# A change to a kernel

A Trainium2 kernel in Tile for eight cores. Each change is traced through the code before it is run; then its result is given, and at the end why.

## The kernel

This version passes the check below.

~~~python
from contextlib import ExitStack
import ml_dtypes
import numpy as np
import concourse.bass as bass
import concourse.tile as tile
from concourse import mybir
F32 = mybir.dt.float32
BF = mybir.dt.bfloat16
ACT = mybir.ActivationFunctionType
ALU = mybir.AluOpType
AX = mybir.AxisListType
P = 128
NT = 8
NE = 8
EPS = 1e-5
def input_shard_spec():
    return {"L0_attn_x": (("core_a", "core_b", "hbm"), None, None)}
def _dft_tables():
    n = 512
    t = np.arange(256)[:, None].astype(np.float64)
    f = np.arange(256)[None, :].astype(np.float64)
    ang = 2 * np.pi * t * f / n
    alt = (-1.0) ** np.arange(256)
    fa = np.cos(ang)
    fb = -np.sin(ang)
    fb[:, 0] = alt
    fwd = np.concatenate([fa, fb], axis=1)
    ia = 2.0 / n * np.cos(ang)
    ia[:, 0] = 1.0 / n
    ib = -2.0 / n * np.sin(ang)
    ib[:, 0] = alt / n
    inv = np.concatenate([ia, ib], axis=1).T
    fwd2 = fwd.reshape(128, 2, 512)
    fwdk = fwd[:128].reshape(128, 1, 512)
    inv2 = inv.reshape(4, 128, 128, 2).transpose(1, 0, 3, 2)
    return (
        np.concatenate([fwd2.reshape(128, -1), fwdk.reshape(128, -1), inv2.reshape(128, -1)], axis=1)
        .astype(ml_dtypes.bfloat16)
    )
def kernel(tc: tile.TileContext, ins: dict, outs: list) -> None:
    nc = tc.nc
    dft_d = nc.inline_tensor(_dft_tables(), name="dfttab")
    hs_np = np.zeros((P, 16), np.float32)
    hs_np[np.arange(P), np.arange(P) // 8] = 1.0
    cst_d = nc.inline_tensor(np.concatenate([np.eye(P), hs_np], axis=1).astype(ml_dtypes.bfloat16), name="csttab")
    kd = nc.dram_tensor("kd", [2, P, 512], BF)
    with ExitStack() as ctx:
        const = ctx.enter_context(tc.tile_pool(name="const", bufs=1))
        work = ctx.enter_context(tc.tile_pool(name="work", bufs=2))
        big = ctx.enter_context(tc.tile_pool(name="big", bufs=1))
        hpool = ctx.enter_context(tc.tile_pool(name="hp", bufs=3))
        pup = ctx.enter_context(tc.tile_pool(name="pup", bufs=3, space=bass.MemoryType.PSUM))
        pdn = ctx.enter_context(tc.tile_pool(name="pdn", bufs=2, space=bass.MemoryType.PSUM))
        pms = ctx.enter_context(tc.tile_pool(name="pms", bufs=3, space=bass.MemoryType.PSUM))
        x_sb = const.tile([P, NT, P], BF, name="x_sb")
        xr = ins["L0_attn_x"][:, :, :].rearrange("b (p k) d -> p b (k d)", k=2)
        xsv = x_sb[:].rearrange("p (b k) d -> p b (k d)", k=2)
        nc.sync.dma_start(out=xsv[:, 0:2], in_=xr[:, 0:2])
        cst = const.tile([P, P + 16], BF, name="cst")
        nc.scalar.dma_start(out=cst[:], in_=cst_d[:, :])
        identb = cst[:, 0:P]
        hsum = cst[:, P:P + 16]
        wg0 = const.tile([P, NE], BF, name="wg0")
        wq = const.tile([P, P], BF, name="wq")
        wdn = const.tile([P, 32], BF, name="wdn")
        wup = const.tile([32, 256], BF, name="wup")
        wout = const.tile([P, P], BF, name="wout")
        win0 = const.tile([P, NE, 512], BF, tag="w0a", name="win0")
        wou0 = const.tile([P, NE, 4, P], BF, tag="w0b", name="wou0")
        win1 = const.tile([P, NE, 512], BF, name="win1")
        wou1 = const.tile([P, NE, 4, P], BF, name="wou1")
        def load_experts(eng, lo, hi, win, wou, wi_d, wo_d):
            eng.dma_start(out=win[:, lo:hi], in_=wi_d[lo:hi].rearrange("e d m -> d e m"))
            eng.dma_start(
                out=wou[:, lo:hi].rearrange("p e c d -> p e (c d)"),
                in_=wo_d[lo:hi].rearrange("e (p c) d -> p e (c d)", c=4),
            )
        brw = const.tile([16, 512], BF, name="brw")
        NR = 13
        rows = const.tile([NR, P], BF, name="rows")
        nc.vector.memset(rows[:], 0.0)
        nc.scalar.dma_start(out=brw[0:8], in_=ins["L0_ffn_b_in"][:, :])
        load_experts(nc.scalar, 0, 1, win0, wou0, ins["L0_ffn_W_in"], ins["L0_ffn_W_out"])
        nc.sync.dma_start(out=xsv[:, 2:4], in_=xr[:, 2:4])
        nc.sync.dma_start(out=wdn[:], in_=ins["L0_attn_Wdown"][:, :])
        nc.sync.dma_start(out=wup[:], in_=ins["L0_attn_Wup"][:, :])
        nc.sync.dma_start(out=rows[12:13, 0:32], in_=ins["L0_attn_bdown"][None, :])
        nc.sync.dma_start(out=rows[8:9], in_=ins["L0_attn_bq"][None, :])
        nc.sync.dma_start(out=wq[:], in_=ins["L0_attn_Wq"][:, :])
        nc.sync.dma_start(out=wg0[:], in_=ins["L0_ffn_W_gate"][:, :])
        nc.scalar.dma_start(out=brw[8:16], in_=ins["L1_ffn_b1"][:, :])
        nc.scalar.dma_start(out=rows[0:8], in_=ins["L1_ffn_gate_w"][:, :])
        nc.scalar.dma_start(out=rows[10:11], in_=ins["L1_attn_gamma"][None, :])
        nc.scalar.dma_start(out=rows[11:12], in_=ins["L1_attn_beta"][None, :])
        bvr = const.tile([1, 256], BF, name="bvr")
        nc.sync.dma_start(out=bvr[:], in_=ins["L0_attn_bup"][None, :])
        load_experts(nc.sync, 1, 2, win0, wou0, ins["L0_ffn_W_in"], ins["L0_ffn_W_out"])
        for e in (2, 4, 6):
            load_experts(nc.sync, e, e + 2, win0, wou0, ins["L0_ffn_W_in"], ins["L0_ffn_W_out"])
        nc.sync.dma_start(out=wout[:], in_=ins["L0_attn_Wout"][:, :])
        bo0 = const.tile([9, P], BF, name="bo0")
        nc.sync.dma_start(out=bo0[0:8], in_=ins["L0_ffn_b_out"][:, :])
        nc.sync.dma_start(out=bo0[8:9], in_=ins["L0_attn_bout"][None, :])
        def late_loads():
            nc.sync.dma_start(out=bo1[0:8], in_=ins["L1_ffn_b2"][:, :])
            nc.sync.dma_start(out=bo1[8:9], in_=ins["L1_attn_b_out"][None, :])
            nc.sync.dma_start(out=kk[:, 0], in_=ins["L1_attn_k0"][0])
            nc.sync.dma_start(out=kk[:, 1], in_=ins["L1_attn_k1"][0])
            nc.sync.dma_start(out=wi1[:], in_=ins["L1_attn_W_in"][:, :])
            nc.sync.dma_start(out=bi1[:], in_=ins["L1_attn_b_in"][None, :])
            nc.sync.dma_start(out=wo1[:], in_=ins["L1_attn_W_out"][:, :])
            nc.sync.dma_start(out=dft[:], in_=dft_d[:, :])
            for q in range(4):
                load_experts(nc.sync, 2 * q, 2 * q + 2, win1, wou1, ins["L1_ffn_w1"], ins["L1_ffn_w2"])
        bo1 = const.tile([9, P], BF, name="bo1")
        kk = const.tile([P, 2, P], BF, name="kk")
        wi1 = const.tile([P, 384], BF, name="wi1")
        bi1 = const.tile([1, 384], BF, name="bi1")
        wo1 = const.tile([P, P], BF, name="wo1")
        dft = const.tile([P, 2560], BF, name="dft")
        fwd = dft[:, 0:1024].rearrange("p (k f) -> p k f", k=2)
        fwdk = dft[:, 1024:1536]
        inv = dft[:, 1536:2560].rearrange("p (m k t) -> p m k t", m=4, k=2)
        identf = const.tile([P, P], F32, name="identf_s")
        nc.vector.tensor_copy(identf[:], identb)
        ones = const.tile([1, P], BF, name="ones")
        nc.vector.memset(ones[:], 1.0)
        negh = const.tile([P, NT], F32, name="negh")
        nc.gpsimd.memset(negh[:], -0.5)
        def psm(shape, dt=F32):
            return pms.tile(shape, dt, tag="ms", name="ms")
        def rstd(var_ap, n, tag):
            r = work.tile([P, n], F32, tag="rstd" + tag, name="rstd")
            ve = work.tile([P, n], F32, tag="ve" + tag, name="ve")
            nc.vector.tensor_scalar(ve[:], var_ap, EPS, None, ALU.add)
            nc.gpsimd.tensor_tensor(r[:], ve[:], negh[:, 0:n], ALU.pow)
            return r
        def layernorm(src, tag):
            st = work.tile([P, 4, 6], F32, tag="st" + tag, name="st")
            mv = work.tile([P, 4, 2], F32, tag="mv" + tag, name="mv")
            for t in range(4):
                nc.vector.bn_stats(st[:, t], src[:, t])
                nc.vector.bn_aggr(mv[:, t], st[:, t])
            r = rstd(mv[:, :, 1], 4, tag)
            xn = big.tile([P, 4, P], F32, tag="xn" + tag, name="xn", bufs=2)
            for t in range(4):
                nc.vector.tensor_scalar(xn[:, t], src[:, t], mv[:, t, 0:1], r[:, t:t + 1], ALU.subtract, ALU.mult)
            return xn, mv, r
        def transpose_hilo(xn, tag):
            pt = psm([P, 4, P])
            for t in range(4):
                nc.tensor.transpose(pt[:, t], xn[:, t], identf[:])
            hi = big.tile([P, 4 * P], BF, tag="hi" + tag, name="hi", bufs=2)
            lo = big.tile([P, 4 * P], BF, tag="lo" + tag, name="lo", bufs=2)
            nc.scalar.copy(hi[:], pt[:].rearrange("p a b -> p (a b)"))
            nc.vector.tensor_tensor(lo[:], pt[:].rearrange("p a b -> p (a b)"), hi[:], ALU.subtract)
            return hi, lo
        def gate(hi, lo, wg, tag):
            pl = psm([P, 4, NE])
            for t in range(4):
                sl = slice(t * P, (t + 1) * P)
                nc.tensor.matmul(pl[:, t], hi[:, sl], wg, start=True, stop=False)
                nc.tensor.matmul(pl[:, t], lo[:, sl], wg, start=False, stop=True)
            lg = work.tile([P, 4, NE], F32, tag="lg" + tag, name="lg")
            nc.vector.tensor_copy(lg[:], pl[:])
            m8 = work.tile([P, 4, 8], F32, tag="m8" + tag, name="m8")
            for t in range(4):
                nc.vector.max(m8[:, t], lg[:, t])
            df = work.tile([P, 4], F32, tag="df" + tag, name="df")
            nc.vector.tensor_tensor(df[:], m8[:, :, 0], m8[:, :, 1], ALU.subtract)
            th = work.tile([P, 4], F32, tag="th" + tag, name="th")
            nc.scalar.activation(th[:], df[:], ACT.Tanh, scale=0.5)
            w2 = work.tile([P, 4], F32, tag="w2" + tag, name="w2")
            nc.vector.tensor_scalar(w2[:], th[:], -0.5, 0.5, ALU.mult, ALU.add)
            eq = work.tile([P, 4, NE], F32, tag="eq" + tag, name="eq")
            ge = work.tile([P, 4, NE], F32, tag="ge" + tag, name="ge")
            b8 = lambda ap: ap.unsqueeze(2).to_broadcast([P, 4, NE])
            nc.vector.tensor_tensor(eq[:], lg[:], b8(m8[:, :, 0]), ALU.is_equal)
            nc.vector.tensor_tensor(ge[:], lg[:], b8(m8[:, :, 1]), ALU.is_ge)
            nc.vector.tensor_tensor(eq[:], eq[:], b8(th[:]), ALU.mult)
            nc.vector.tensor_tensor(ge[:], ge[:], b8(w2[:]), ALU.mult)
            c = work.tile([P, 4, 9], F32, tag="c" + tag, name="c")
            nc.vector.memset(c[:, :, 8:9], 1.0)
            nc.vector.tensor_tensor(c[:, :, 0:8], eq[:], ge[:], ALU.add)
            pc = psm([9, 4, P])
            for t in range(4):
                nc.tensor.transpose(pc[:, t], c[:, t], identf[:])
            cT = work.tile([9, 4 * P], BF, tag="cT" + tag, name="cT")
            nc.scalar.copy(cT[:], pc[:].rearrange("p a b -> p (a b)"))
            return c, cT
        def expert(st, e, win, wou, layer):
            hi, c = st["hi"], st["c"]
            h = hpool.tile([P, 4, 512], BF, tag="h", name="h")
            wv = win[:, e].rearrange("d (m c) -> d c m", c=4)
            for ch in range(4):
                pu = pup.tile([P, 512], F32, tag="up", name="pu")
                nc.tensor.matmul(pu[:], wv[:, ch], hi[:], start=True, stop=True)
                nc.scalar.activation(h[:, ch], pu[:], ACT.Gelu, bias=bcol[:, ch, 8 * layer + e:8 * layer + e + 1])
            py = pdn.tile([P, 4, P], F32, tag="dn", name="py")
            for t in range(4):
                for ch in range(4):
                    nc.tensor.matmul(py[:, t], h[:, ch, t * P:(t + 1) * P], wou[:, e, ch], start=(ch == 0), stop=(ch == 3))
            if layer == 1 and e == NE - 1:
                pre = big.tile([P, 4, P], F32, tag="pre", name="pre")
                nc.vector.tensor_tensor(pre[:], st["acc"], st["att"][:], ALU.add)
                for t in range(4):
                    nc.vector.scalar_tensor_tensor(st["out"][:, t], py[:, t], c[:, t, e:e + 1], pre[:, t], ALU.mult, ALU.add)
                return
            z = work.tile([P, 4, P], BF, tag="z", name="z", bufs=3)
            nc.vector.tensor_tensor(z[:], py[:], c[:, :, e:e + 1].to_broadcast([P, 4, P]), ALU.mult)
            nacc = big.tile([P, 4, P], F32, tag="acc", name="acc", bufs=4)
            nc.gpsimd.tensor_tensor(nacc[:], st["acc"], z[:], ALU.add)
            st["acc"] = nacc[:]
        pbc = psm([P, 4, 16], BF)
        bcol = const.tile([P, 4, 16], F32, name="bcol")
        bv4 = brw[:].rearrange("e (m c) -> e c m", c=4)
        for ch in range(4):
            nc.tensor.transpose(pbc[:, ch], bv4[:, ch], identb[0:16, 0:16])
        nc.vector.tensor_copy(bcol[:], pbc[:])
        pr = psm([P, NR], BF)
        nc.tensor.transpose(pr[:, 0:NR], rows[:], identb[0:NR, 0:NR])
        cols = const.tile([P, NR], F32, name="cols")
        nc.vector.tensor_copy(cols[:], pr[:])
        wg1 = const.tile([P, NE], BF, name="wg1")
        nc.vector.tensor_copy(wg1[:], pr[:, 0:8])
        beta_b = const.tile([P, 1], BF, name="beta_b")
        nc.vector.tensor_copy(beta_b[:], pr[:, 11:12])
        kbias = const.tile([P, 1], F32, name="kbias")
        wupk = const.tile([32, P], BF, name="wupk")
        wupv = const.tile([32, P], BF, name="wupv")
        bvp = const.tile([1, P], BF, name="bvp")
        bkp = const.tile([1, P], BF, name="bkp")
        nc.vector.tensor_copy(bkp[:].rearrange("l (d h) -> l d h", d=8), bvr[:].rearrange("l (h two d) -> l two d h", two=2, d=8)[:, 0])
        nc.vector.tensor_copy(wupk[:].rearrange("l (d h) -> l d h", d=8), wup[:].rearrange("l (h two d) -> l two d h", two=2, d=8)[:, 0])
        nc.vector.tensor_copy(wupv[:].rearrange("l (d h) -> l d h", d=8), wup[:].rearrange("l (h two d) -> l two d h", two=2, d=8)[:, 1])
        nc.vector.tensor_copy(bvp[:].rearrange("l (d h) -> l d h", d=8), bvr[:].rearrange("l (h two d) -> l two d h", two=2, d=8)[:, 1])
        pkb = psm([P, 1])
        nc.tensor.matmul(pkb[:], bkp[:], ones[:, 0:1], start=True, stop=True)
        nc.vector.tensor_copy(kbias[:], pkb[:])
        S0 = [dict(), dict()]
        S1 = [dict(), dict()]
        def ln0(hf):
            xh = x_sb[:, 4 * hf:4 * hf + 4]
            xn, mv, r = layernorm(xh, "a")
            hi, lo = transpose_hilo(xn, "a")
            S0[hf].update(xh=xh, hi=hi, lo=lo, acc=xh)
        def gate0(hf):
            st = S0[hf]
            st["c"], st["cT"] = gate(st["hi"], st["lo"], wg0[:], "a")
        def proj_k(hf):
            hi = S0[hf]["hi"]
            pl = psm([32, 512])
            nc.tensor.matmul(pl[:], wdn[:], hi[:], start=True, stop=True)
            latT = work.tile([32, 512], BF, tag="latT", name="latT")
            nc.scalar.activation(latT[:], pl[:], ACT.Identity, bias=cols[0:32, 12:13])
            pk = psm([P, 512])
            nc.tensor.matmul(pk[:], wupk[:], latT[:], start=True, stop=True)
            kT = work.tile([P, 512], BF, tag="kT", name="kT")
            nc.scalar.activation(kT[:], pk[:], ACT.Identity, bias=kbias[:])
            nc.sync.dma_start(out=kd[hf], in_=kT[:])
            ks = []
            for g in range(0, 16, 4):
                kg = big.tile([P, 4, 512], BF, tag="ks", name="ks", bufs=5)
                ks.append(kg)
                base = kd[hf, g:g + 4]
                src = bass.AP(base.tensor, base.offset, [[0, 16], [16 * 512, 8], [1, 4 * 512]])
                nc.sync.dma_start(out=kg[:].rearrange("p g t -> p (g t)"), in_=src)
            S0[hf].update(ks=ks, latT=latT)
        def proj_qv(hf):
            hi, latT = S0[hf]["hi"], S0[hf]["latT"]
            pq = psm([P, 512])
            nc.tensor.matmul(pq[:], wq[:], hi[:], start=True, stop=True)
            qT = work.tile([P, 512], BF, tag="qT", name="qT")
            nc.scalar.activation(qT[:], pq[:], ACT.Identity, bias=cols[:, 8:9])
            pv = psm([P, 4, P])
            for t in range(4):
                nc.tensor.matmul(pv[:, t], latT[:, t * P:(t + 1) * P], wupv[:], start=True, stop=False)
                nc.tensor.matmul(pv[:, t], ones[:], bvp[:], start=False, stop=True)
            vt = work.tile([P, 4, P], BF, tag="vt", name="vt")
            nc.scalar.copy(vt[:], pv[:])
            S0[hf].update(qT=qT, vt=vt)
        def scores(hf):
            ks, qT = S0[hf]["ks"], S0[hf]["qT"]
            for kg in ks:
                nc.vector.tensor_tensor(kg[:], kg[:], qT[:].unsqueeze(1).to_broadcast([P, 4, 512]), ALU.mult)
            sc = work.tile([P, 4, 16, 16], F32, tag="sc", name="sc", bufs=1)
            for t2 in range(2):
                ps = psm([P, 2, 16, 16])
                for tt in range(2):
                    t = 2 * t2 + tt
                    for g in range(16):
                        nc.tensor.matmul(ps[:, tt, g], ks[g // 4][:, g % 4, t * P:(t + 1) * P], hsum, start=True, stop=True)
                psv = ps[:].rearrange("p t g h -> p t h g")
                mx = work.tile([P, 2, 16], F32, tag="mx", name="mx")
                nc.vector.tensor_reduce(mx[:], psv, AX.X, ALU.max)
                nc.vector.tensor_tensor(sc[:, 2 * t2:2 * t2 + 2], psv, mx[:].unsqueeze(3).to_broadcast([P, 2, 16, 16]), ALU.subtract)
            ex = work.tile([P, 4, 16, 16], BF, tag="ex", name="ex")
            nc.scalar.activation(ex[:], sc[:], ACT.Exp, scale=float(1.0 / np.sqrt(8.0)))
            sm = work.tile([P, 4, 16], F32, tag="sm", name="sm")
            nc.vector.tensor_reduce(sm[:], ex[:], AX.X, ALU.add)
            rc = work.tile([P, 4, 16], F32, tag="rc", name="rc")
            nc.vector.reciprocal(rc[:], sm[:])
            S0[hf].update(ex=ex, rc=rc)
        def attend(hf):
            ex, rc, vt, cT = (S0[hf][k] for k in ("ex", "rc", "vt", "cT"))
            t4 = work.tile([P, 4, P, 4], BF, tag="t4", name="t4", bufs=1)
            for t in range(4):
                pd = big.tile([P, 16, 8, 16], BF, tag="pd", name="pd", bufs=2)
                nc.vector.tensor_tensor(
                    pd[:],
                    ex[:, t].unsqueeze(2).to_broadcast([P, 16, 8, 16]),
                    vt[:, t].rearrange("p (d g) -> p d g", g=16).unsqueeze(1).to_broadcast([P, 16, 8, 16]),
                    ALU.mult,
                )
                pf = pd[:].rearrange("p h d g -> p (h d) g")
                t8 = work.tile([P, P, 8], BF, tag="t8", name="t8")
                nc.vector.tensor_tensor(t8[:], pf[:, :, 0:8], pf[:, :, 8:16], ALU.add)
                nc.vector.tensor_tensor(t4[:, t], t8[:, :, 0:4], t8[:, :, 4:8], ALU.add)
            t4 = t4[:].rearrange("p t c g -> p (t c) g")
            t2_ = work.tile([P, 512, 2], BF, tag="t2", name="t2", bufs=1)
            nc.vector.tensor_tensor(t2_[:], t4[:, :, 0:2], t4[:, :, 2:4], ALU.add)
            t1_ = work.tile([P, 512], F32, tag="t1", name="t1", bufs=1)
            nc.vector.tensor_tensor(t1_[:], t2_[:, :, 0], t2_[:, :, 1], ALU.add)
            ob = work.tile([P, 4, P], BF, tag="ob", name="ob")
            nc.vector.tensor_tensor(
                ob[:].rearrange("p t (h d) -> p (t h) d", d=8),
                t1_[:].rearrange("p (a d) -> p a d", d=8),
                rc[:].rearrange("p t h -> p (t h)").unsqueeze(2).to_broadcast([P, 64, 8]),
                ALU.mult,
            )
            po = psm([P, 4, P], BF)
            for t in range(4):
                nc.tensor.transpose(po[:, t], ob[:, t], identb)
            oT = work.tile([P, 512], BF, tag="oT", name="oT")
            nc.scalar.copy(oT[:], po[:].rearrange("p a b -> p (a b)"))
            pa = psm([P, 4, P])
            for t in range(4):
                sl = slice(t * P, (t + 1) * P)
                nc.tensor.matmul(pa[:, t], cT[:, sl], bo0[:], start=True, stop=False)
                nc.tensor.matmul(pa[:, t], oT[:, sl], wout[:], start=False, stop=True)
            att_o = big.tile([P, 4, P], F32, tag="att_o", name="att_o", bufs=2)
            nc.scalar.copy(att_o[:], pa[:])
            S0[hf]["att"] = att_o
        def finish0(hf):
            x1 = big.tile([P, 4, P], F32, tag="x1", name="x1", bufs=2)
            nc.vector.tensor_tensor(x1[:], S0[hf]["att"][:], S0[hf]["acc"], ALU.add)
            S1[hf]["x1"] = x1
        def moe0(hf, lo, hi):
            for e in range(lo, hi):
                expert(S0[hf], e, win0, wou0, 0)
        def moe1(hf, lo, hi):
            for e in range(lo, hi):
                expert(S1[hf], e, win1, wou1, 1)
        wig = const.tile([P, 384], BF, name="wig")
        brow = const.tile([1, 384], BF, name="brow")
        bb = const.tile([P, 384], F32, name="bb")
        CT = const.tile([P, 2, 4, 2, P], BF, name="CT")
        def setup1():
            nc.vector.tensor_scalar(wig[:], wi1[:], cols[:, 10:11], None, ALU.mult)
            pb = psm([1, 384])
            nc.tensor.matmul(pb[:], beta_b[:], wi1[:], start=True, stop=True)
            nc.vector.tensor_tensor(brow[:], pb[:], bi1[:], ALU.add)
            pbb = psm([P, 384])
            nc.tensor.matmul(pbb[:], ones[:], brow[:], start=True, stop=True)
            nc.scalar.copy(bb[:], pbb[:])
            for i in range(2):
                pk = psm([P, P], BF)
                nc.tensor.transpose(pk[:], kk[:, i], identb)
                kT_ = work.tile([P, P], BF, tag="kTt", name="kTt")
                nc.scalar.copy(kT_[:], pk[:])
                pf = psm([P, 4, P])
                for m in range(4):
                    nc.tensor.matmul(pf[:, m], fwdk[:, m * P:(m + 1) * P], kT_[:], start=True, stop=True)
                nc.scalar.copy(CT[:, i, 0], pf[:, 0:2])
                nc.scalar.copy(CT[:, i, 3], pf[:, 0:2])
                nc.scalar.copy(CT[:, i, 2], pf[:, 2:4])
                nc.vector.tensor_scalar(CT[:, i, 1], pf[:, 2:4], -1.0, None, ALU.mult)
                nc.vector.tensor_copy(CT[0:1, i, 3, 0], pf[0:1, 2])
                nc.vector.memset(CT[0:1, i, 1, 0], 0.0)
                nc.vector.memset(CT[0:1, i, 2, 0], 0.0)
        def conv(src, i):
            ab = work.tile([P, 4, 256], BF, tag="cab", name="cab")
            for m2 in range(2):
                pf = psm([P, 2, 256])
                for mm in range(2):
                    m = 2 * m2 + mm
                    for k in range(2):
                        nc.tensor.matmul(pf[:, mm], fwd[:, k, m * P:(m + 1) * P], src[:, k], start=(k == 0), stop=(k == 1))
                nc.scalar.copy(ab[:, 2 * m2:2 * m2 + 2], pf[:])
            y = work.tile([P, 4, 256], BF, tag="cy", name="cy")
            t1 = work.tile([P, 2, 256], BF, tag="ct1", name="ct1")
            v4 = lambda ap: ap.rearrange("p k (b d) -> p k b d", b=2)
            cb = lambda j: CT[:, i, j].unsqueeze(2).to_broadcast([P, 2, 2, P])
            for o, (ja, jb) in enumerate(((0, 1), (2, 3))):
                yo = y[:, 2 * o:2 * o + 2]
                nc.vector.tensor_tensor(v4(yo), v4(ab[:, 0:2]), cb(ja), ALU.mult)
                nc.vector.tensor_tensor(v4(t1[:]), v4(ab[:, 2:4]), cb(jb), ALU.mult)
                nc.vector.tensor_tensor(yo, yo, t1[:], ALU.add)
            po = psm([P, 2, 256])
            for k in range(2):
                for m in range(4):
                    nc.tensor.matmul(po[:, k], inv[:, m, k], y[:, m], start=(m == 0), stop=(m == 3))
            return po
        every = [const.tile([P, 8, 512], BF, tag="w0" + "ab"[i], name="every%d" % i) for i in range(2)]
        mine = const.tile([P, 2, 4, P], BF, name="mine")
        ov = outs[0][:, :, :].rearrange("(r b) (p k) d -> p r b (k d)", r=8, k=2)
        S1[0]["out"], S1[1]["out"] = mine[:, 0], mine[:, 1]
        coll = tc.collective(replica_groups=[list(range(8))], shared_outs=[every[0][:], every[1][:]], sems=2)
        cc = coll.__enter__()
        def ln1(hf):
            x1 = S1[hf]["x1"]
            xn, mv, r1 = layernorm(x1, "b")
            hi, lo = transpose_hilo(xn, "b")
            S1[hf].update(hi=hi, lo=lo, mv=mv, r1=r1)
            xs = big.tile([P, 4, P], F32, tag="xs", name="xs", bufs=2)
            nc.gpsimd.tensor_tensor(xs[:], x1[:], xn[:], ALU.add)
            S1[hf]["acc"] = xs[:]
        def gate1(hf):
            st = S1[hf]
            st["c"], st["cT"] = gate(st["hi"], st["lo"], wg1[:], "b")
        def proj1(hf):
            hi, mv, r1 = (S1[hf][k] for k in ("hi", "mv", "r1"))
            v2 = work.tile([P, 4], F32, tag="v2", name="v2")
            nc.vector.tensor_tensor(v2[:], r1[:], r1[:], ALU.mult)
            nc.vector.tensor_tensor(v2[:], v2[:], mv[:, :, 1], ALU.mult)
            r2 = rstd(v2[:], 4, "b2")
            pj = big.tile([P, 3, 2, 2, P], BF, tag="pj", name="pj", bufs=2)
            for t in range(4):
                pp = psm([P, 384])
                nc.tensor.matmul(pp[:], hi[:, t * P:(t + 1) * P], wig[:], start=True, stop=True)
                nc.vector.scalar_tensor_tensor(pj[:, :, t % 2, t // 2], pp[:].rearrange("p (w d) -> p w d", w=3), r2[:, t:t + 1], bb[:].rearrange("p (w d) -> p w d", w=3), ALU.mult, ALU.add)
            S1[hf]["pj"] = pj
        def conv1(hf):
            pj = S1[hf]["pj"]
            f2 = lambda w: pj[:, w].rearrange("p k b d -> p k (b d)")
            y1 = conv(f2(0), 0)
            z1 = work.tile([P, 2, 256], BF, tag="z1", name="z1")
            nc.vector.tensor_tensor(z1[:], y1[:], f2(1), ALU.mult)
            S1[hf].update(z1=z1, f2=f2)
        def conv2(hf):
            z1, f2, cT = (S1[hf][k] for k in ("z1", "f2", "cT"))
            y2 = conv(z1[:], 1)
            z2 = work.tile([P, 2, 256], BF, tag="z2", name="z2")
            nc.vector.tensor_tensor(z2[:], y2[:], f2(2), ALU.mult)
            pz = psm([P, 4, P], BF)
            for t in range(4):
                nc.tensor.transpose(pz[:, t], z2[:, t % 2, (t // 2) * P:(t // 2 + 1) * P], identb)
            zT = work.tile([P, 512], BF, tag="zT", name="zT")
            nc.scalar.copy(zT[:], pz[:].rearrange("p a b -> p (a b)"))
            pa = psm([P, 4, P])
            for t in range(4):
                sl = slice(t * P, (t + 1) * P)
                nc.tensor.matmul(pa[:, t], cT[:, sl], bo1[:], start=True, stop=False)
                nc.tensor.matmul(pa[:, t], zT[:, sl], wo1[:], start=False, stop=True)
            accB = big.tile([P, 4, P], F32, tag="accB", name="accB", bufs=2)
            nc.scalar.copy(accB[:], pa[:])
            S1[hf]["att"] = accB
        def emit(hf):
            cc.remote_dma_broadcast_einops(every[hf][:], mine[:, hf].rearrange("p t d -> p (t d)"), remote_sem=cc.sems[hf], repeat="R p f -> S p R f")
            cc.wait_inc(cc.sems[hf], 16, acquire=[every[hf][:]])
            for b in range(2):
                for r2_ in range(2):
                    eng = nc.sync if r2_ else nc.scalar
                    eng.dma_start(out=ov[:, 4 * r2_:4 * r2_ + 4, 2 * hf + b], in_=every[hf][:, 4 * r2_:4 * r2_ + 4].rearrange("p r (b f) -> p r b f", b=2)[:, :, b])
        ln0(0)
        proj_k(0)
        gate0(0)
        moe0(0, 0, 1)
        proj_qv(0)
        ln0(1)
        proj_k(1)
        moe0(0, 1, 3)
        gate0(1)
        proj_qv(1)
        moe0(0, 3, 4)
        late_loads()
        scores(0)
        moe0(0, 4, 8)
        attend(0)
        moe0(1, 0, 3)
        finish0(0)
        scores(1)
        setup1()
        ln1(0)
        gate1(0)
        moe0(1, 3, 6)
        attend(1)
        proj1(0)
        moe0(1, 6, 8)
        finish0(1)
        moe1(0, 0, 3)
        ln1(1)
        gate1(1)
        conv1(0)
        moe1(0, 3, 6)
        proj1(1)
        conv2(0)
        moe1(0, 6, 8)
        emit(0)
        moe1(1, 0, 2)
        conv1(1)
        moe1(1, 2, 4)
        conv2(1)
        moe1(1, 4, 8)
        emit(1)
        coll.__exit__(None, None, None)
~~~

## The check

Each version is built for the chip and then run in the instruction-level simulator with its race detector on. The run must end, and the outputs must be finite and agree with the reference within bounds. A version can fail by a data race, a semaphore race, a deadlock, NaN or inf, wrong values, a read of memory that it has not written, or a refusal by the build. The simulator fills memory that was never written with NaN and refuses most reads of bytes that still belong to an earlier tile. Tile gives a tile its slot at its first write; tiles of one tag take their slots in the order in which the code first writes them, while other ready work may be reordered; a deadlock over slots is found when the kernel is built. The race detector takes semaphore waits and drains, with what follows from them, as order. Queue order serves between TensorE's matmuls and transposes, except in the row-tile case below; on another engine it does not order a compute instruction's write after an earlier compute instruction's read, whatever the distance. It also counts as data races, when nothing orders them, two engines on one PSUM bank and 32-partition quadrant, reads included; two matmuls from different row tiles of one tiling mode into one bank and quadrant; and two Pool instructions in which different Q7 cores both read or both write the same 16 partitions, the cores being counted from each operand's start partition. A wait on an engine's compute instruction covers its earlier compute instructions. Most reads of SBUF or PSUM bytes last written under another tensor's name are refused, padding included.

## Change 1, to the kernel above

~~~diff
--- before.py
+++ after.py
@@ -76,34 +76,38 @@
                 in_=wo_d[lo:hi].rearrange("e (p c) d -> p e (c d)", c=4),
             )
         brw = const.tile([16, 512], BF, name="brw")
-        NR = 13
-        rows = const.tile([NR, P], BF, name="rows")
+        rows = const.tile([3, P], BF, name="rows")
+        rowsb = const.tile([10, P], BF, name="rowsb")
+        bvp = const.tile([1, P], BF, name="bvp")
         nc.vector.memset(rows[:], 0.0)
+        bup_p = ins["L0_attn_bup"].rearrange("(h two d) -> two d h", two=2, d=8)
         nc.scalar.dma_start(out=brw[0:8], in_=ins["L0_ffn_b_in"][:, :])
+        nc.sync.dma_start(out=xsv[:, 2:4], in_=xr[:, 2:4])
+        nc.gpsimd.dma_start(out=brw[8:16], in_=ins["L1_ffn_b1"][:, :])
         load_experts(nc.scalar, 0, 1, win0, wou0, ins["L0_ffn_W_in"], ins["L0_ffn_W_out"])
-        nc.sync.dma_start(out=xsv[:, 2:4], in_=xr[:, 2:4])
         nc.sync.dma_start(out=wdn[:], in_=ins["L0_attn_Wdown"][:, :])
+        nc.sync.dma_start(out=rows[0:1, 0:32], in_=ins["L0_attn_bdown"][None, :])
         nc.sync.dma_start(out=wup[:], in_=ins["L0_attn_Wup"][:, :])
-        nc.sync.dma_start(out=rows[12:13, 0:32], in_=ins["L0_attn_bdown"][None, :])
-        nc.sync.dma_start(out=rows[8:9], in_=ins["L0_attn_bq"][None, :])
+        nc.gpsimd.dma_start(out=rows[2:3].rearrange("o (d h) -> o d h", d=8), in_=bup_p[0:1])
+        nc.sync.dma_start(out=wg0[:], in_=ins["L0_ffn_W_gate"][:, :])
+        nc.sync.dma_start(out=rows[1:2], in_=ins["L0_attn_bq"][None, :])
         nc.sync.dma_start(out=wq[:], in_=ins["L0_attn_Wq"][:, :])
-        nc.sync.dma_start(out=wg0[:], in_=ins["L0_ffn_W_gate"][:, :])
-        nc.scalar.dma_start(out=brw[8:16], in_=ins["L1_ffn_b1"][:, :])
-        nc.scalar.dma_start(out=rows[0:8], in_=ins["L1_ffn_gate_w"][:, :])
-        nc.scalar.dma_start(out=rows[10:11], in_=ins["L1_attn_gamma"][None, :])
-        nc.scalar.dma_start(out=rows[11:12], in_=ins["L1_attn_beta"][None, :])
-        bvr = const.tile([1, 256], BF, name="bvr")
-        nc.sync.dma_start(out=bvr[:], in_=ins["L0_attn_bup"][None, :])
+        nc.gpsimd.dma_start(out=bvp[:].rearrange("o (d h) -> o d h", d=8), in_=bup_p[1:2])
         load_experts(nc.sync, 1, 2, win0, wou0, ins["L0_ffn_W_in"], ins["L0_ffn_W_out"])
         for e in (2, 4, 6):
             load_experts(nc.sync, e, e + 2, win0, wou0, ins["L0_ffn_W_in"], ins["L0_ffn_W_out"])
         nc.sync.dma_start(out=wout[:], in_=ins["L0_attn_Wout"][:, :])
-        bo0 = const.tile([9, P], BF, name="bo0")
-        nc.sync.dma_start(out=bo0[0:8], in_=ins["L0_ffn_b_out"][:, :])
-        nc.sync.dma_start(out=bo0[8:9], in_=ins["L0_attn_bout"][None, :])
+        bo0 = const.tile([P, P], BF, name="bo0")
+        bo1 = const.tile([P, P], BF, name="bo1")
+        def load_bo(bo, experts, mixer):
+            for t in range(4):
+                nc.sync.dma_start(out=bo[32 * t:32 * t + 8], in_=experts[:, :])
+                nc.sync.dma_start(out=bo[32 * t + 8:32 * t + 9], in_=mixer[None, :])
         def late_loads():
-            nc.sync.dma_start(out=bo1[0:8], in_=ins["L1_ffn_b2"][:, :])
-            nc.sync.dma_start(out=bo1[8:9], in_=ins["L1_attn_b_out"][None, :])
+            load_bo(bo0, ins["L0_ffn_b_out"], ins["L0_attn_bout"])
+            nc.sync.dma_start(out=rowsb[0:8], in_=ins["L1_ffn_gate_w"][:, :])
+            nc.sync.dma_start(out=rowsb[8:9], in_=ins["L1_attn_gamma"][None, :])
+            nc.sync.dma_start(out=rowsb[9:10], in_=ins["L1_attn_beta"][None, :])
             nc.sync.dma_start(out=kk[:, 0], in_=ins["L1_attn_k0"][0])
             nc.sync.dma_start(out=kk[:, 1], in_=ins["L1_attn_k1"][0])
             nc.sync.dma_start(out=wi1[:], in_=ins["L1_attn_W_in"][:, :])
@@ -112,7 +116,7 @@
             nc.sync.dma_start(out=dft[:], in_=dft_d[:, :])
             for q in range(4):
                 load_experts(nc.sync, 2 * q, 2 * q + 2, win1, wou1, ins["L1_ffn_w1"], ins["L1_ffn_w2"])
-        bo1 = const.tile([9, P], BF, name="bo1")
+            load_bo(bo1, ins["L1_ffn_b2"], ins["L1_attn_b_out"])
         kk = const.tile([P, 2, P], BF, name="kk")
         wi1 = const.tile([P, 384], BF, name="wi1")
         bi1 = const.tile([1, 384], BF, name="bi1")
@@ -125,6 +129,8 @@
         nc.vector.tensor_copy(identf[:], identb)
         ones = const.tile([1, P], BF, name="ones")
         nc.vector.memset(ones[:], 1.0)
+        warm = const.tile([1, 1], F32, name="warm")
+        nc.scalar.activation(warm[:], ones[:, 0:1], ACT.Gelu)
         negh = const.tile([P, NT], F32, name="negh")
         nc.gpsimd.memset(negh[:], -0.5)
         def psm(shape, dt=F32):
@@ -155,7 +161,10 @@
             nc.scalar.copy(hi[:], pt[:].rearrange("p a b -> p (a b)"))
             nc.vector.tensor_tensor(lo[:], pt[:].rearrange("p a b -> p (a b)"), hi[:], ALU.subtract)
             return hi, lo
-        def gate(hi, lo, wg, tag):
+        cpad = const.tile([P, 2, 2, 4, 32], BF, name="cpad")
+        nc.gpsimd.memset(cpad[:], 0.0)
+        nc.gpsimd.memset(cpad[:, :, :, :, 8:9], 1.0)
+        def gate(hi, lo, wg, tag, hf, layer):
             pl = psm([P, 4, NE])
             for t in range(4):
                 sl = slice(t * P, (t + 1) * P)
@@ -179,64 +188,47 @@
             nc.vector.tensor_tensor(ge[:], lg[:], b8(m8[:, :, 1]), ALU.is_ge)
             nc.vector.tensor_tensor(eq[:], eq[:], b8(th[:]), ALU.mult)
             nc.vector.tensor_tensor(ge[:], ge[:], b8(w2[:]), ALU.mult)
-            c = work.tile([P, 4, 9], F32, tag="c" + tag, name="c")
-            nc.vector.memset(c[:, :, 8:9], 1.0)
-            nc.vector.tensor_tensor(c[:, :, 0:8], eq[:], ge[:], ALU.add)
-            pc = psm([9, 4, P])
-            for t in range(4):
-                nc.tensor.transpose(pc[:, t], c[:, t], identf[:])
-            cT = work.tile([9, 4 * P], BF, tag="cT" + tag, name="cT")
-            nc.scalar.copy(cT[:], pc[:].rearrange("p a b -> p (a b)"))
+            c = work.tile([P, 4, NE], F32, tag="c" + tag, name="c")
+            nc.vector.tensor_tensor(c[:], eq[:], ge[:], ALU.add)
+            cb = cpad[:, hf, layer]
+            nc.gpsimd.tensor_copy(cb[:, :, 0:8], c[:])
+            pc = psm([P, P], BF)
+            nc.tensor.transpose(pc[:], cb.rearrange("p t e -> p (t e)"), identb)
+            cT = work.tile([P, P], BF, tag="cT" + tag, name="cT")
+            nc.scalar.copy(cT[:], pc[:])
             return c, cT
-        def expert(st, e, win, wou, layer):
+        def expert(st, e, win, wou, layer, ts=(0, 1, 2, 3)):
             hi, c = st["hi"], st["c"]
-            h = hpool.tile([P, 4, 512], BF, tag="h", name="h")
+            n, t0 = len(ts), ts[0]
+            tsl = slice(t0, t0 + n)
+            h = hpool.tile([P, 4, n * P], BF, tag="h", name="h")
             wv = win[:, e].rearrange("d (m c) -> d c m", c=4)
             for ch in range(4):
-                pu = pup.tile([P, 512], F32, tag="up", name="pu")
-                nc.tensor.matmul(pu[:], wv[:, ch], hi[:], start=True, stop=True)
+                pu = pup.tile([P, n * P], F32, tag="up", name="pu")
+                nc.tensor.matmul(pu[:], wv[:, ch], hi[:, t0 * P:(t0 + n) * P], start=True, stop=True)
                 nc.scalar.activation(h[:, ch], pu[:], ACT.Gelu, bias=bcol[:, ch, 8 * layer + e:8 * layer + e + 1])
-            py = pdn.tile([P, 4, P], F32, tag="dn", name="py")
-            for t in range(4):
+            py = pdn.tile([P, n, P], F32, tag="dn", name="py")
+            for t in range(n):
                 for ch in range(4):
                     nc.tensor.matmul(py[:, t], h[:, ch, t * P:(t + 1) * P], wou[:, e, ch], start=(ch == 0), stop=(ch == 3))
-            if layer == 1 and e == NE - 1:
-                pre = big.tile([P, 4, P], F32, tag="pre", name="pre")
-                nc.vector.tensor_tensor(pre[:], st["acc"], st["att"][:], ALU.add)
-                for t in range(4):
-                    nc.vector.scalar_tensor_tensor(st["out"][:, t], py[:, t], c[:, t, e:e + 1], pre[:, t], ALU.mult, ALU.add)
+            if e == NE - 1:
+                for t in range(n):
+                    nc.vector.scalar_tensor_tensor(st["out"][:, t0 + t], py[:, t], c[:, t0 + t, e:e + 1], st["pre"][:, t0 + t], ALU.mult, ALU.add)
                 return
-            z = work.tile([P, 4, P], BF, tag="z", name="z", bufs=3)
-            nc.vector.tensor_tensor(z[:], py[:], c[:, :, e:e + 1].to_broadcast([P, 4, P]), ALU.mult)
-            nacc = big.tile([P, 4, P], F32, tag="acc", name="acc", bufs=4)
-            nc.gpsimd.tensor_tensor(nacc[:], st["acc"], z[:], ALU.add)
+            z = work.tile([P, n, P], BF, tag="z", name="z", bufs=4)
+            nc.vector.tensor_tensor(z[:], py[:], c[:, tsl, e:e + 1].to_broadcast([P, n, P]), ALU.mult)
+            if e == 0:
+                st["acc"] = z[:]
+                return
+            old = st["acc"] if n == 4 else st["acc"][:, tsl]
+            nacc = big.tile([P, 4, P], F32, tag="acc", name="acc", bufs=4) if n == 4 else st["part"]
+            nc.gpsimd.tensor_tensor(nacc[:, tsl], old, z[:], ALU.add)
             st["acc"] = nacc[:]
-        pbc = psm([P, 4, 16], BF)
-        bcol = const.tile([P, 4, 16], F32, name="bcol")
-        bv4 = brw[:].rearrange("e (m c) -> e c m", c=4)
-        for ch in range(4):
-            nc.tensor.transpose(pbc[:, ch], bv4[:, ch], identb[0:16, 0:16])
-        nc.vector.tensor_copy(bcol[:], pbc[:])
-        pr = psm([P, NR], BF)
-        nc.tensor.transpose(pr[:, 0:NR], rows[:], identb[0:NR, 0:NR])
-        cols = const.tile([P, NR], F32, name="cols")
-        nc.vector.tensor_copy(cols[:], pr[:])
-        wg1 = const.tile([P, NE], BF, name="wg1")
-        nc.vector.tensor_copy(wg1[:], pr[:, 0:8])
-        beta_b = const.tile([P, 1], BF, name="beta_b")
-        nc.vector.tensor_copy(beta_b[:], pr[:, 11:12])
-        kbias = const.tile([P, 1], F32, name="kbias")
-        wupk = const.tile([32, P], BF, name="wupk")
-        wupv = const.tile([32, P], BF, name="wupv")
-        bvp = const.tile([1, P], BF, name="bvp")
-        bkp = const.tile([1, P], BF, name="bkp")
-        nc.vector.tensor_copy(bkp[:].rearrange("l (d h) -> l d h", d=8), bvr[:].rearrange("l (h two d) -> l two d h", two=2, d=8)[:, 0])
-        nc.vector.tensor_copy(wupk[:].rearrange("l (d h) -> l d h", d=8), wup[:].rearrange("l (h two d) -> l two d h", two=2, d=8)[:, 0])
-        nc.vector.tensor_copy(wupv[:].rearrange("l (d h) -> l d h", d=8), wup[:].rearrange("l (h two d) -> l two d h", two=2, d=8)[:, 1])
-        nc.vector.tensor_copy(bvp[:].rearrange("l (d h) -> l d h", d=8), bvr[:].rearrange("l (h two d) -> l two d h", two=2, d=8)[:, 1])
-        pkb = psm([P, 1])
-        nc.tensor.matmul(pkb[:], bkp[:], ones[:, 0:1], start=True, stop=True)
-        nc.vector.tensor_copy(kbias[:], pkb[:])
+        def add_att(st, ts=(0, 1, 2, 3)):
+            tsl = slice(ts[0], ts[0] + len(ts))
+            if "pre" not in st:
+                st["pre"] = big.tile([P, 4, P], F32, tag="pre", name="pre", bufs=2)
+            nc.gpsimd.tensor_tensor(st["pre"][:, tsl], st["acc"][:, tsl], st["att"][:, tsl], ALU.add)
         S0 = [dict(), dict()]
         S1 = [dict(), dict()]
         def ln0(hf):
@@ -244,34 +236,49 @@
             xn, mv, r = layernorm(xh, "a")
             hi, lo = transpose_hilo(xn, "a")
             S0[hf].update(xh=xh, hi=hi, lo=lo, acc=xh)
+        ln0(0)
+        pbc = psm([P, 4, 16], BF)
+        bcol = const.tile([P, 4, 16], F32, name="bcol")
+        bv4 = brw[:].rearrange("e (m c) -> e c m", c=4)
+        for ch in range(4):
+            nc.tensor.transpose(pbc[:, ch], bv4[:, ch], identb[0:16, 0:16])
+        nc.vector.tensor_copy(bcol[:], pbc[:])
+        wupk = const.tile([32, P], BF, name="wupk")
+        wupv = const.tile([32, P], BF, name="wupv")
+        for i, w in enumerate((wupk, wupv)):
+            nc.vector.tensor_copy(w[:].rearrange("l (d h) -> l d h", d=8), wup[:].rearrange("l (h two d) -> l two d h", two=2, d=8)[:, i])
+        pr = psm([P, 4], BF)
+        nc.tensor.transpose(pr[:, 0:3], rows[:], identb[0:3, 0:3])
+        cols = const.tile([P, 3], F32, name="cols")
+        nc.vector.tensor_copy(cols[:], pr[:, 0:3])
         def gate0(hf):
             st = S0[hf]
-            st["c"], st["cT"] = gate(st["hi"], st["lo"], wg0[:], "a")
+            st["c"], st["cT"] = gate(st["hi"], st["lo"], wg0[:], "a", hf, 0)
         def proj_k(hf):
             hi = S0[hf]["hi"]
             pl = psm([32, 512])
             nc.tensor.matmul(pl[:], wdn[:], hi[:], start=True, stop=True)
             latT = work.tile([32, 512], BF, tag="latT", name="latT")
-            nc.scalar.activation(latT[:], pl[:], ACT.Identity, bias=cols[0:32, 12:13])
+            nc.scalar.activation(latT[:], pl[:], ACT.Identity, bias=cols[0:32, 0:1])
             pk = psm([P, 512])
             nc.tensor.matmul(pk[:], wupk[:], latT[:], start=True, stop=True)
             kT = work.tile([P, 512], BF, tag="kT", name="kT")
-            nc.scalar.activation(kT[:], pk[:], ACT.Identity, bias=kbias[:])
-            nc.sync.dma_start(out=kd[hf], in_=kT[:])
+            nc.scalar.activation(kT[:], pk[:], ACT.Identity, bias=cols[:, 2:3])
+            nc.gpsimd.dma_start(out=kd[hf], in_=kT[:])
             ks = []
             for g in range(0, 16, 4):
                 kg = big.tile([P, 4, 512], BF, tag="ks", name="ks", bufs=5)
                 ks.append(kg)
                 base = kd[hf, g:g + 4]
                 src = bass.AP(base.tensor, base.offset, [[0, 16], [16 * 512, 8], [1, 4 * 512]])
-                nc.sync.dma_start(out=kg[:].rearrange("p g t -> p (g t)"), in_=src)
+                nc.gpsimd.dma_start(out=kg[:].rearrange("p g t -> p (g t)"), in_=src)
             S0[hf].update(ks=ks, latT=latT)
         def proj_qv(hf):
             hi, latT = S0[hf]["hi"], S0[hf]["latT"]
             pq = psm([P, 512])
             nc.tensor.matmul(pq[:], wq[:], hi[:], start=True, stop=True)
             qT = work.tile([P, 512], BF, tag="qT", name="qT")
-            nc.scalar.activation(qT[:], pq[:], ACT.Identity, bias=cols[:, 8:9])
+            nc.scalar.activation(qT[:], pq[:], ACT.Identity, bias=cols[:, 1:2])
             pv = psm([P, 4, P])
             for t in range(4):
                 nc.tensor.matmul(pv[:, t], latT[:, t * P:(t + 1) * P], wupv[:], start=True, stop=False)
@@ -283,7 +290,7 @@
             ks, qT = S0[hf]["ks"], S0[hf]["qT"]
             for kg in ks:
                 nc.vector.tensor_tensor(kg[:], kg[:], qT[:].unsqueeze(1).to_broadcast([P, 4, 512]), ALU.mult)
-            sc = work.tile([P, 4, 16, 16], F32, tag="sc", name="sc", bufs=1)
+            sc = work.tile([P, 4, 16, 16], F32, tag="sc", name="sc", bufs=2)
             for t2 in range(2):
                 ps = psm([P, 2, 16, 16])
                 for tt in range(2):
@@ -294,6 +301,9 @@
                 mx = work.tile([P, 2, 16], F32, tag="mx", name="mx")
                 nc.vector.tensor_reduce(mx[:], psv, AX.X, ALU.max)
                 nc.vector.tensor_tensor(sc[:, 2 * t2:2 * t2 + 2], psv, mx[:].unsqueeze(3).to_broadcast([P, 2, 16, 16]), ALU.subtract)
+            S0[hf]["sc"] = sc
+        def soft(hf):
+            sc = S0[hf]["sc"]
             ex = work.tile([P, 4, 16, 16], BF, tag="ex", name="ex")
             nc.scalar.activation(ex[:], sc[:], ACT.Exp, scale=float(1.0 / np.sqrt(8.0)))
             sm = work.tile([P, 4, 16], F32, tag="sm", name="sm")
@@ -336,29 +346,43 @@
             pa = psm([P, 4, P])
             for t in range(4):
                 sl = slice(t * P, (t + 1) * P)
-                nc.tensor.matmul(pa[:, t], cT[:, sl], bo0[:], start=True, stop=False)
+                nc.tensor.matmul(pa[:, t], cT[32 * t:32 * t + 9], bo0[32 * t:32 * t + 9], start=True, stop=False, tile_position=(32 * t, 0))
                 nc.tensor.matmul(pa[:, t], oT[:, sl], wout[:], start=False, stop=True)
-            att_o = big.tile([P, 4, P], F32, tag="att_o", name="att_o", bufs=2)
-            nc.scalar.copy(att_o[:], pa[:])
-            S0[hf]["att"] = att_o
-        def finish0(hf):
-            x1 = big.tile([P, 4, P], F32, tag="x1", name="x1", bufs=2)
-            nc.vector.tensor_tensor(x1[:], S0[hf]["att"][:], S0[hf]["acc"], ALU.add)
-            S1[hf]["x1"] = x1
+            att = big.tile([P, 4, P], F32, tag="att", name="att", bufs=2)
+            nc.vector.tensor_tensor(att[:], pa[:], S0[hf]["xh"], ALU.add)
+            S0[hf]["att"] = att
         def moe0(hf, lo, hi):
             for e in range(lo, hi):
+                if e == NE - 1:
+                    add_att(S0[hf])
+                    S1[hf]["x1"] = S0[hf]["out"] = big.tile([P, 4, P], F32, tag="x1", name="x1", bufs=2)
                 expert(S0[hf], e, win0, wou0, 0)
         def moe1(hf, lo, hi):
             for e in range(lo, hi):
                 expert(S1[hf], e, win1, wou1, 1)
+        def end1(hf, b):
+            st, ts = S1[hf], (2 * b, 2 * b + 1)
+            if "part" not in st:
+                st["base"] = st["acc"]
+                st["part"] = big.tile([P, 4, P], F32, tag="acc", name="acc", bufs=4)
+            st["acc"] = st["base"]
+            expert(st, 6, win1, wou1, 1, ts)
+            add_att(st, ts)
+            expert(st, 7, win1, wou1, 1, ts)
         wig = const.tile([P, 384], BF, name="wig")
+        colsb = const.tile([P, 10], BF, name="colsb")
+        gam = const.tile([P, 1], F32, name="gam")
         brow = const.tile([1, 384], BF, name="brow")
         bb = const.tile([P, 384], F32, name="bb")
         CT = const.tile([P, 2, 4, 2, P], BF, name="CT")
         def setup1():
-            nc.vector.tensor_scalar(wig[:], wi1[:], cols[:, 10:11], None, ALU.mult)
+            pr = psm([P, 10], BF)
+            nc.tensor.transpose(pr[:], rowsb[:], identb[0:10, 0:10])
+            nc.vector.tensor_copy(colsb[:], pr[:])
+            nc.vector.tensor_copy(gam[:], pr[:, 8:9])
+            nc.vector.tensor_scalar(wig[:], wi1[:], gam[:], None, ALU.mult)
             pb = psm([1, 384])
-            nc.tensor.matmul(pb[:], beta_b[:], wi1[:], start=True, stop=True)
+            nc.tensor.matmul(pb[:], colsb[:, 9:10], wi1[:], start=True, stop=True)
             nc.vector.tensor_tensor(brow[:], pb[:], bi1[:], ALU.add)
             pbb = psm([P, 384])
             nc.tensor.matmul(pbb[:], ones[:], brow[:], start=True, stop=True)
@@ -401,11 +425,11 @@
                 for m in range(4):
                     nc.tensor.matmul(po[:, k], inv[:, m, k], y[:, m], start=(m == 0), stop=(m == 3))
             return po
-        every = [const.tile([P, 8, 512], BF, tag="w0" + "ab"[i], name="every%d" % i) for i in range(2)]
+        every = [const.tile([P, 2, 8, 256], BF, tag="w0" + "ab"[i], name="every%d" % i) for i in range(2)]
         mine = const.tile([P, 2, 4, P], BF, name="mine")
         ov = outs[0][:, :, :].rearrange("(r b) (p k) d -> p r b (k d)", r=8, k=2)
         S1[0]["out"], S1[1]["out"] = mine[:, 0], mine[:, 1]
-        coll = tc.collective(replica_groups=[list(range(8))], shared_outs=[every[0][:], every[1][:]], sems=2)
+        coll = tc.collective(replica_groups=[list(range(8))], shared_outs=[every[0][:], every[1][:]], sems=4)
         cc = coll.__enter__()
         def ln1(hf):
             x1 = S1[hf]["x1"]
@@ -414,10 +438,10 @@
             S1[hf].update(hi=hi, lo=lo, mv=mv, r1=r1)
             xs = big.tile([P, 4, P], F32, tag="xs", name="xs", bufs=2)
             nc.gpsimd.tensor_tensor(xs[:], x1[:], xn[:], ALU.add)
-            S1[hf]["acc"] = xs[:]
+            S1[hf]["xs"] = xs
         def gate1(hf):
             st = S1[hf]
-            st["c"], st["cT"] = gate(st["hi"], st["lo"], wg1[:], "b")
+            st["c"], st["cT"] = gate(st["hi"], st["lo"], colsb[:, 0:8], "b", hf, 1)
         def proj1(hf):
             hi, mv, r1 = (S1[hf][k] for k in ("hi", "mv", "r1"))
             v2 = work.tile([P, 4], F32, tag="v2", name="v2")
@@ -450,19 +474,18 @@
             pa = psm([P, 4, P])
             for t in range(4):
                 sl = slice(t * P, (t + 1) * P)
-                nc.tensor.matmul(pa[:, t], cT[:, sl], bo1[:], start=True, stop=False)
+                nc.tensor.matmul(pa[:, t], cT[32 * t:32 * t + 9], bo1[32 * t:32 * t + 9], start=True, stop=False, tile_position=(32 * t, 0))
                 nc.tensor.matmul(pa[:, t], zT[:, sl], wo1[:], start=False, stop=True)
-            accB = big.tile([P, 4, P], F32, tag="accB", name="accB", bufs=2)
-            nc.scalar.copy(accB[:], pa[:])
-            S1[hf]["att"] = accB
-        def emit(hf):
-            cc.remote_dma_broadcast_einops(every[hf][:], mine[:, hf].rearrange("p t d -> p (t d)"), remote_sem=cc.sems[hf], repeat="R p f -> S p R f")
-            cc.wait_inc(cc.sems[hf], 16, acquire=[every[hf][:]])
-            for b in range(2):
-                for r2_ in range(2):
-                    eng = nc.sync if r2_ else nc.scalar
-                    eng.dma_start(out=ov[:, 4 * r2_:4 * r2_ + 4, 2 * hf + b], in_=every[hf][:, 4 * r2_:4 * r2_ + 4].rearrange("p r (b f) -> p r b f", b=2)[:, :, b])
-        ln0(0)
+            att = big.tile([P, 4, P], F32, tag="att", name="att", bufs=2)
+            nc.vector.tensor_tensor(att[:], pa[:], S1[hf]["xs"][:], ALU.add)
+            S1[hf]["att"] = att
+        def emit(hf, b):
+            ev, sem = every[hf][:, b], cc.sems[2 * hf + b]
+            cc.remote_dma_broadcast_einops(ev, mine[:, hf, 2 * b:2 * b + 2].rearrange("p t d -> p (t d)"), remote_sem=sem, repeat="R p f -> S p R f")
+            cc.wait_inc(sem, 16, acquire=[ev])
+            for r2_ in range(2):
+                eng = nc.sync if r2_ else nc.scalar
+                eng.dma_start(out=ov[:, 4 * r2_:4 * r2_ + 4, 2 * hf + b], in_=ev[:, 4 * r2_:4 * r2_ + 4])
         proj_k(0)
         gate0(0)
         moe0(0, 0, 1)
@@ -472,14 +495,16 @@
         moe0(0, 1, 3)
         gate0(1)
         proj_qv(1)
-        moe0(0, 3, 4)
         late_loads()
         scores(0)
-        moe0(0, 4, 8)
+        moe0(0, 3, 5)
+        scores(1)
+        soft(0)
+        soft(1)
+        moe0(0, 5, 7)
         attend(0)
+        moe0(0, 7, 8)
         moe0(1, 0, 3)
-        finish0(0)
-        scores(1)
         setup1()
         ln1(0)
         gate1(0)
@@ -487,20 +512,25 @@
         attend(1)
         proj1(0)
         moe0(1, 6, 8)
-        finish0(1)
         moe1(0, 0, 3)
         ln1(1)
         gate1(1)
         conv1(0)
-        moe1(0, 3, 6)
+        moe1(0, 3, 5)
         proj1(1)
         conv2(0)
-        moe1(0, 6, 8)
-        emit(0)
+        moe1(0, 5, 6)
+        end1(0, 0)
+        emit(0, 0)
+        end1(0, 1)
+        emit(0, 1)
         moe1(1, 0, 2)
         conv1(1)
         moe1(1, 2, 4)
         conv2(1)
-        moe1(1, 4, 8)
-        emit(1)
+        moe1(1, 4, 6)
+        end1(1, 0)
+        emit(1, 0)
+        end1(1, 1)
+        emit(1, 1)
         coll.__exit__(None, None, None)
~~~

### Trace

1. The hunks, in order.
 - Loads: `rows` shrinks to [3,P]; new `rowsb` [10,P]; `bvp` is now loaded by DMA; `bup_p` is a permuted DRAM view. `bo0`/`bo1` become [P,P], with four copies at partitions 32t. Some DMAs move to the gpsimd queue.
 - `warm`: a dummy Gelu.
 - Gate: `cpad` [P,2,2,4,32], a Pool copy, one 128x128 BF transpose, `cT` [P,P].
 - `expert`: takes `ts`; expert 0 starts `acc` as `z`; expert 7 writes `st["out"]` from `st["pre"]`; `z` has bufs=4; `add_att` is new.
 - Setup: `ln0(0)` comes first; `pr` is [P,4]; `wg1`, `beta_b`, `kbias`, `bkp`, `bvr` go.
 - `kd` and `ks` DMAs go to gpsimd; `sc` bufs=2; `soft` is split off.
 - Bias matmuls carry `tile_position=(32 * t, 0)`; one tag `att` replaces `att_o`/`accB`.
 - `end1`, `emit(hf, b)`, four semaphores, `every` as [P,2,8,256]; a new call order.

2. Bias rows. `rows[0:1, 0:32]` is bdown, row 1 is bq, row 2 is the k half of bup. Row 0 past column 32 is zero from the memset. `bup_p[0:1]` is [1,8,16] with steps 8,1,16; the destination `"o (d h) -> o d h"` is [1,8,16]. Element (d,h) comes from h*16+0*8+d, which is what the removed `bkp` copy produced. The old `kbias` was that row times one, so `cols[:, 2:3]` has the same meaning. The source's last dim is strided; the Trainium skill's DMA page says such a dim lowers to one descriptor per element, and 128 of them is small. No cast occurs, since before the change the source fed the BF tile `bvr` on HWDGE.

3. Does the odd transpose `pr[:, 0:3]` damage anything? A 2-byte transpose writes slots in pairs and an odd count zeroes the next half-word (PSUM page). `psm([P, 4], BF)` leaves that slot inside the tile, and only 0:3 is read. `rowsb` gives 10, an even count. `colsb[:, 0:8]` is BF [P,8], written in `setup1()` before `gate1(0)` in code. `gam` is an F32 scalar. Closed.

4. Gate layout. `cpad[:, hf, layer]` is [P,4,32]; its flattened column is 32t+e, so after the transpose partition 32t+e of `cT` holds weight e for token block t, row 32t+8 holds 1.0, and the rest is zero from the memset. All 128 columns are written before the transpose reads them. The Pool copy uses SBUF on both sides. The memsets and the copy start at partition 0, so each Q7 core stays on its own 16 partitions. `cT[32t:32t+9]` is [9,128] against `bo0[32t:32t+9]` [9,128]: for t=0, 0..8; t=1, 32..40; t=3, 96..104. `load_bo` writes exactly those rows, and `late_loads()` precedes `attend(0)`. The unwritten rows of `bo` are never read.

5. Row tiles into one bank. `pa` [P,4,P] F32 is one bank. The bias matmuls t=0 and t=1 come from row tiles 0 and 32 of one mode and write all quadrants of that bank. Is that a race? Between them in code stands `nc.tensor.matmul(pa[:, t], oT[:, sl], wout[:], start=False, stop=True)`, a full 128-row matmul in another tiling mode. Sequence: bias0 (32 rows), full0 (128), bias1, full1, bias2, full2, bias3, full3. No two neighbouring writes are different row tiles of one mode. Each full matmul spans all rows, so bias0, full0, bias1 form a chain.
 Could bias1 move ahead of full0 while `oT` is late? Tile keeps queue order for two TensorE instructions in one bank of a tensor, so the sequence stands. The `start=True` of bias1 clears the bank's bits only after full0 has finished column group 0. The remaining risk is whether the detector credits the full matmul as the link. `conv2` has the same shape.

6. Slots of `ks`, bufs=5. `proj_k(0)` takes four; `proj_k(1)` takes the fifth and then needs three that `scores(0)` frees. These DMAs now sit on Pool. `scores(0)` needs a `ms` slot, whose order passes through `pc` of `gate0(1)`, which needs the Pool copy that follows the DMAs in code. Is that a cycle? Only if Pool must keep code order past a DMA without a slot. A tile without a slot is not ready, and other ready work may be reordered; the copy is of another tag and does not depend on the DMA. The copy goes first, then `scores(0)` frees the slots. Closed under that rule.

7. `scores(1)` before `soft(0)`: `sc` has two buffers, `ex`, `sm` and `rc` have two each, so both halves live until `attend`. Three of the Pool DMAs for `ks(1)` follow `scores(0)`. No hold.

8. Accumulation. Layer 0: `acc` starts at z0; e=1 writes nacc = z0+z1 and so on to e=6. `add_att` adds `att` = pa+xh, and expert 7 adds its term: the sum is x + attention + all eight experts. `S0[hf]["acc"]=xh` from `ln0` is replaced at e=0, so x counts once. Layer 1: `att` = pa+`xs`. For both halves `attend` or `conv2` comes before the `add_att` that reads `att`.
 `z` as `acc` is held from e=0 to e=1; four buffers cover z0, z1 and z2.

9. `end1(0, 0)`: `base` is the sum through e=5 and `part` a new `acc` tile. Expert 6 with ts=(0,1): `old` = base[:,0:2], writes `part[:, 0:2]`. `add_att` reads `part[:, 0:2]` and writes `pre[:, 0:2]`; expert 7 reads `pre[:, 0]` and `pre[:, 1]`. `end1(0, 1)` resets `acc` to base and uses 2:4. Is an unwritten half of `part` read? `st["acc"][:, tsl]` always matches the half just written. `h` is [P,4,256], indexed by local t; `c` is indexed by `t0 + t`. `moe1` covers 0..5 for both halves: 0-3, 3-5, 5-6 and 0-2, 2-4, 4-6.
 Slots of `acc`: base, part and a chain of two fit four.

10. `att` and `pre`, bufs=2, first writes S0[0], S0[1], S1[0], S1[1]. `att` S1[0] waits for `add_att(S0[0])`, which precedes it. No cycle.

11. `emit`. `mine[:, hf, 2b:2b+2]` flattens to 256; `ev` is [P,8,256], the old form at half width. There is one semaphore per (hf, b), index 2hf+b = 0..3 with `sems=4`; each is waited once for 16, as one broadcast gave before. The broadcast of b=0 reads `mine` t 0,1 while `end1(hf,1)` writes t 2,3: disjoint. Remote writes of b=1 land in `every[hf][:, 1]` while b=0 is stored: disjoint. The output index is `2 * hf + b`, with t = 2b+k from the `(b k)` layout: right. `every` is still 8192 bytes per partition, on the `w0a`/`w0b` slots, after the last `win0`/`wou0` readers. The collective's internals are not printed.

12. Space in bytes: `sc` +4096, `cpad` +1024, `z` +1024, `pre` +2048, `att` -4096, `cT` -3072, `bvr`/`bkp` -768. The net is near zero. PSUM remains 3+2+3 banks.

13. Weighing. No certain fault was found. The riskiest access is the row-tiled bias matmul into the shared bank of `pa`, closed by the full-array `oT`/`zT` matmul between each two, in queue order. Second is the `ks` wait on Pool, closed by reordering of ready work. The forecast is a pass.

Verdict before the run: it passes the check (chance of passing: 75 in 100).

### Result

The version failed with a data race.

~~~text
concourse.bass_interp.WorkerRaceCondition: Worker process crashed during simulation: 1 (exit code 1), 2 (exit code 1), 3 (exit code 1), 4 (exit code 1), 5 (exit code 1), 6 (exit code 1), 7 (exit code 1), 8 (exit code 1)
Worker 1 raised bass_rust.PsumBankConflict: PSUM bank conflict (core 0): PE WRITE(ms_859) and the earlier PE WRITE(ms_859) both use PSUM bank 7, partitions 0-31, and nothing orders them: the earlier instruction is PE instruction #856 and engine PE is only synchronized with PE instructions through #828. PSUM collision: two Tensor Engine matmuls from different row tiles (stationary operands at SBUF partitions 32 and 64, tiling mode 32x128) write the same PSUM bank quadrant (partitions 0-127 and 0-127) without ordering. The PE array runs different row tiles of one tiling mode concurrently; on trn [cut]
Prior Instruction I-862 :  PE Matmult wait:S[DMAHW0_88]>=64 out=[dt.float32@ms_859_set+128:[[512, 128], [1, 128]]] in=[dt.bfloat16@bo0_155_set+4096:[[128, 9], [1, 128]], dt.bfloat16@cT_278_set+4096:[[128, 9], [1, 128]]] start_tensor_calc=True stop_tensor_calc=False tile_size=(32, 128) tile_position=(32, 0) ldweights=False  layer=timed_kernel
Current Instruction I-864 :  PE Matmult wait:S[DMAHW1_88]>=64 out=[dt.float32@ms_859_set+256:[[512, 128], [1, 128]]] in=[dt.bfloat16@bo0_155_set+8192:[[128, 9], [1, 128]], dt.bfloat16@cT_278_set+8192:[[128, 9], [1, 128]]] start_tensor_calc=True stop_tensor_calc=False tile_size=(32, 128) tile_position=(64, 0) ldweights=False  layer=timed_kernel
Prior Instruction Traceback:
File "kernel.py", line 505, in kernel
attend(0)
File "kernel.py", line 349, in attend
nc.tensor.matmul(pa[:, t], cT[32 * t:32 * t + 9], bo0[32 * t:32 * t + 9], start=True, stop=False, tile_position=(32 * t, 0))
~~~

## Trying a fix

The message names two TensorE writes to ms_859, bank 7: prior I-862 at tile_position (32, 0), current I-864 at (64, 0), tiling mode 32x128; the text is cut after "on trn". PE instruction #856 is the earlier one, and PE is synchronized only through #828. These are the bias matmuls of `attend(0)` for t=1 and t=2. The change's operand slices starting at partition `32 * t` put them on different row tiles, all writing the bank of `pa`. The `oT` matmul coded between them is queue order, not synchronization, so step 5's chain does not count. `conv2` repeats it. A repair needs full-array bias matmuls: `cT` already has 128 rows, so a zeroed `bo` with one column block per t keeps the single transpose; four banks would exceed `pms`.

~~~diff
--- before.py
+++ after.py
@@ -98,10 +98,12 @@
             load_experts(nc.sync, e, e + 2, win0, wou0, ins["L0_ffn_W_in"], ins["L0_ffn_W_out"])
         nc.sync.dma_start(out=wout[:], in_=ins["L0_attn_Wout"][:, :])
-        bo0 = const.tile([P, P], BF, name="bo0")
-        bo1 = const.tile([P, P], BF, name="bo1")
+        bo0 = const.tile([P, 4, P], BF, name="bo0")
+        bo1 = const.tile([P, 4, P], BF, name="bo1")
+        nc.gpsimd.memset(bo0[:], 0.0)
+        nc.gpsimd.memset(bo1[:], 0.0)
         def load_bo(bo, experts, mixer):
             for t in range(4):
-                nc.sync.dma_start(out=bo[32 * t:32 * t + 8], in_=experts[:, :])
-                nc.sync.dma_start(out=bo[32 * t + 8:32 * t + 9], in_=mixer[None, :])
+                nc.sync.dma_start(out=bo[32 * t:32 * t + 8, t], in_=experts[:, :])
+                nc.sync.dma_start(out=bo[32 * t + 8:32 * t + 9, t], in_=mixer[None, :])
         def late_loads():
             load_bo(bo0, ins["L0_ffn_b_out"], ins["L0_attn_bout"])
@@ -347,5 +349,5 @@
             for t in range(4):
                 sl = slice(t * P, (t + 1) * P)
-                nc.tensor.matmul(pa[:, t], cT[32 * t:32 * t + 9], bo0[32 * t:32 * t + 9], start=True, stop=False, tile_position=(32 * t, 0))
+                nc.tensor.matmul(pa[:, t], cT[:], bo0[:, t], start=True, stop=False)
                 nc.tensor.matmul(pa[:, t], oT[:, sl], wout[:], start=False, stop=True)
             att = big.tile([P, 4, P], F32, tag="att", name="att", bufs=2)
@@ -475,5 +477,5 @@
             for t in range(4):
                 sl = slice(t * P, (t + 1) * P)
-                nc.tensor.matmul(pa[:, t], cT[32 * t:32 * t + 9], bo1[32 * t:32 * t + 9], start=True, stop=False, tile_position=(32 * t, 0))
+                nc.tensor.matmul(pa[:, t], cT[:], bo1[:, t], start=True, stop=False)
                 nc.tensor.matmul(pa[:, t], zT[:, sl], wo1[:], start=False, stop=True)
             att = big.tile([P, 4, P], F32, tag="att", name="att", bufs=2)
~~~

Every matmul into `pa` now spans all 128 rows, so queue order serves in both functions. Row 32t+e of `bo` is nonzero only in block t; the other blocks of `cT` meet finite zeros, and the memsets precede the DMAs by tracked dependence. The two tiles grow by 1536 bytes per partition together; a count of the printed tiles gives about 211.6 KB against 208 KiB (213.0 KB), which is tight. A later fault in the split ending or the collective may still show. Chance of passing: 77 in 100.

The patched version passed the check.

The pass confirms that the build places the larger tiles and that the zero-padded products give right values; it does not confirm the count of 211.6 KB, and the patched version was not run on a chip. The patch cures the fault and keeps the single transpose and `cpad`. It gives up the nine-row bias matmuls and 1536 bytes per partition. The `conv2` hunk was not run alone. No other place needs mending. The try says that a repair needs full-array bias matmuls. They are one way, not the only one: the kernel above passes with nine-row bias operands that all start at partition 0.

## Why change 1 failed

The deciding rule is the check's: queue order serves between TensorE's matmuls and transposes "except in the row-tile case below", two matmuls from different row tiles of one tiling mode into one bank and quadrant. The Trainium skill's PSUM page also leaves it to software to synchronize row tiles that write one bank.

Before the change, `cT[:, sl]` and `bo0[:]` both started at partition 0, and so did the operands of the `oT` matmul, so queue order was enough.

Here a full-array matmul is queued between the two, and nothing was run on a chip, so harm from this pair is not shown.

The trace in hindsight. Step 5 went wrong. It found the right lines and bank, then closed with "No two neighbouring writes are different row tiles of one mode". The check's exception is not limited to neighbours, and the message shows that the 128-row matmul coded between the two did not serve as an ordering link. The step even left open whether the detector credits the link, yet step 13 called the suspicion "closed" by it. `conv2` was noticed there and passed over on the same ground.

Step 11 says each semaphore "is waited once": `wait_inc` only declares the count, and the later stores of `ev` wait for it. The 16 itself is right, 2 from each of 8 senders. Step 13's second risk, the `ks` slots, was no failure: the patched version passed with those lines unchanged.

To carry over. When a change makes matmuls from different row tiles of one tiling mode write one PSUM bank and quadrant, look for order between them from a semaphore wait or a drain, or from what follows from these, and do not count a full-array matmul in the same queue as order. Keeping the operands on one row tile, or padding them with zeros to 128 rows, avoids the question.
